# Masked graph attention with output projection, ReLU, residual and layer normalisation

A Trainium2 kernel in raw Bass, and a series of changes to it. Each change is traced through the code, then its result is given.

`project` loops over 16 batches, transposes `x`, and forms q, k and v as three-term products of high and low F32R parts, storing them in `qk_parts` and `v_all`. `attend` runs 8 rounds of 2 batches, 128 query tiles per round, as a software pipeline whose engines each follow the same slot numbering. PE computes scores, transposes, mixing and output projection; DVE adds the mask, takes the row extreme and does the residual and statistics; ACT does the exponentials and part of the PSUM evacuation. GpSimd builds `mask`, scales `prob` rows by `row_inv`, and finishes layer normalisation in `finish`. Rings of 2 or 4 slots hold the tiles, and counting semaphores, most of them read through `until`, order producers and consumers, including Pool instructions among themselves.

## The reference

~~~python
import numpy as np
import jax
import jax.numpy as jnp
def _softmax(x, axis=-1):
    return jax.nn.softmax(x, axis=axis)
def _gelu(x):
    return jax.nn.gelu(x, approximate=True)
def _silu(x):
    return jax.nn.silu(x)
def _sigmoid(x):
    return jax.nn.sigmoid(x)
def _layernorm(x, axis=-1, eps=1e-5):
    m = jnp.mean(x, axis=axis, keepdims=True)
    v = jnp.var(x, axis=axis, keepdims=True)
    return (x - m) / jnp.sqrt(v + eps)
def _scatter_add(tgt, idx, src, axis=0):
    return tgt.at[idx].add(src)
def _segment_sum(src, seg, n):
    return jax.ops.segment_sum(src, seg, n)
kernel_name = 'mk_adj_resnorm_d1_adj_512_bc9177'
def setup_inputs(seed: int = 0):
    np.random.seed(seed)
    _w = jnp.asarray
    def _rec_inputs():
        import jax
        import jax.numpy as jnp
        _gk = jax.random.key(seed)
        x = 7.22e-05 + 1 * jax.random.normal(jax.random.fold_in(_gk, 1), (16, 1024, 512), jnp.float32)
        _w = (1.0 + jnp.arange(1024, dtype=jnp.float32)) ** -0.5
        _w = _w / _w.mean()
        _pij = jnp.clip(0.00390625 * _w[:, None] * _w[None, :], 0.0, 1.0)
        _a = jax.random.uniform(jax.random.fold_in(_gk, 2), (16, 1024, 1024)) < _pij
        adj = _a.astype(jnp.int32)
        return x, adj
    x, adj = _rec_inputs()
    def _L0_gnn_setup():
        import jax, jax.numpy as jnp
        import numpy as np
        EMBED_DIM = 512
        N_HEADS = 8
        HEAD_DIM = EMBED_DIM // N_HEADS
        NEG_INF = -1000000000.0
        key = jax.random.key(seed)
        ks = jax.random.split(key, 10)
        bs, n_agents = (64, 256)
        inputs = jax.random.normal(ks[0], (bs, n_agents, EMBED_DIM), dtype=jnp.float32)
        adj = jax.random.randint(ks[1], (bs, n_agents, n_agents), 0, 2, dtype=jnp.int32)
        s = 1.0 / np.sqrt(EMBED_DIM)
        Wq = jax.random.normal(ks[2], (EMBED_DIM, EMBED_DIM), dtype=jnp.float32) * s
        Wk = jax.random.normal(ks[3], (EMBED_DIM, EMBED_DIM), dtype=jnp.float32) * s
        Wv = jax.random.normal(ks[4], (EMBED_DIM, EMBED_DIM), dtype=jnp.float32) * s
        Wo = jax.random.normal(ks[5], (EMBED_DIM, EMBED_DIM), dtype=jnp.float32) * s
        bq = jnp.zeros((EMBED_DIM,), jnp.float32)
        bk = jnp.zeros((EMBED_DIM,), jnp.float32)
        bv = jnp.zeros((EMBED_DIM,), jnp.float32)
        bo = jnp.zeros((EMBED_DIM,), jnp.float32)
        return {'inputs': inputs, 'adj': adj, 'Wq': Wq, 'bq': bq, 'Wk': Wk, 'bk': bk, 'Wv': Wv, 'bv': bv, 'Wo': Wo, 'bo': bo}
    _L0_gnn_all = _L0_gnn_setup()
    _L0_gnn_in = {k: v for k, v in _L0_gnn_all.items() if k in ('Wq', 'bq', 'Wk', 'bk', 'Wv', 'bv', 'Wo', 'bo', )}
    del _L0_gnn_all
    return {
        "x": x,
        "adj": adj,
        "L0_gnn_Wq": _L0_gnn_in["Wq"],
        "L0_gnn_bq": _L0_gnn_in["bq"],
        "L0_gnn_Wk": _L0_gnn_in["Wk"],
        "L0_gnn_bk": _L0_gnn_in["bk"],
        "L0_gnn_Wv": _L0_gnn_in["Wv"],
        "L0_gnn_bv": _L0_gnn_in["bv"],
        "L0_gnn_Wo": _L0_gnn_in["Wo"],
        "L0_gnn_bo": _L0_gnn_in["bo"],
    }
def reference(x, adj, L0_gnn_Wq, L0_gnn_bq, L0_gnn_Wk, L0_gnn_bk, L0_gnn_Wv, L0_gnn_bv, L0_gnn_Wo, L0_gnn_bo):
    import jax
    import jax.numpy as jnp
    def _L0_gnn_ref(inputs, adj, Wq, bq, Wk, bk, Wv, bv, Wo, bo):
        import jax, jax.numpy as jnp
        import numpy as np
        EMBED_DIM = 512
        N_HEADS = 8
        HEAD_DIM = EMBED_DIM // N_HEADS
        NEG_INF = -1000000000.0
        bs, n, _ = inputs.shape
        q = (inputs @ Wq + bq).reshape(bs, n, N_HEADS, HEAD_DIM)
        k = (inputs @ Wk + bk).reshape(bs, n, N_HEADS, HEAD_DIM)
        v = (inputs @ Wv + bv).reshape(bs, n, N_HEADS, HEAD_DIM)
        logits = jnp.einsum('bqhd,bkhd->bhqk', q, k) / np.sqrt(HEAD_DIM)
        mask = (adj > 0)[:, None, :, :]
        logits = jnp.where(mask, logits, NEG_INF)
        attn = jax.nn.softmax(logits, axis=-1)
        out = jnp.einsum('bhqk,bkhd->bqhd', attn, v).reshape(bs, n, EMBED_DIM)
        out = out @ Wo + bo
        return jax.nn.relu(out)
    x = _layernorm(x + _L0_gnn_ref(x, adj, L0_gnn_Wq, L0_gnn_bq, L0_gnn_Wk, L0_gnn_bk, L0_gnn_Wv, L0_gnn_bv, L0_gnn_Wo, L0_gnn_bo), axis=-1)
    return x
_drawn_inputs = setup_inputs
def setup_inputs(seed=0):
    import zlib
    import numpy as np
    out = dict(_drawn_inputs(seed))
    spreads = {'L0_gnn_bq': (0.0, 0.348),
     'L0_gnn_bk': (0.0, 0.8),
     'L0_gnn_bv': (0.0, 0.1),
     'L0_gnn_bo': (0.0, 0.1)}
    factors = {}
    for name, (base, spread) in spreads.items():
        noise = np.random.default_rng([zlib.crc32(name.encode()), seed]).standard_normal(out[name].shape)
        drawn = base * np.exp(spread * noise) if base else spread * noise
        out[name] = jnp.asarray(drawn.astype(out[name].dtype))
    for name, factor in factors.items():
        out[name] = (out[name] * factor).astype(out[name].dtype)
    return out
~~~

## The kernel

This version passes the check below.

~~~python
import concourse.bass as bass
from concourse import mybir
from contextlib import ExitStack
F32 = mybir.dt.float32
F32R = mybir.dt.float32r
BF16 = mybir.dt.bfloat16
I32 = mybir.dt.int32
ALU = mybir.AluOpType
ACT = mybir.ActivationFunctionType
P = 128
BATCH, N, D = 16, 1024, 512
HEADS = 8
HD = D // HEADS
PAIRS = HEADS // 2
KD = D // P
QT = N // P
HALF = 512
SCALE = HD ** -0.5
MASKED = -1e30
LN_EPS = 1e-5
def project(nc, x, wq, bq, wk, bk, wv, bv, qk_parts, v_all):
    XT_ITEMS, QK_ITEMS, V_ITEMS = QT, 2 * PAIRS * 2, QT
    ITEMS = XT_ITEMS + QK_ITEMS + V_ITEMS
    SPLITS = XT_ITEMS + QK_ITEMS
    BANKS = 8
    with ExitStack() as ctx:
        def sb(name, shape, dt):
            return ctx.enter_context(nc.sbuf_tensor(name, shape, dt))
        def sem(name):
            return ctx.enter_context(nc.semaphore(name))
        w_raw = sb("w_raw", [P, 3, KD, D], F32)
        w_hi = sb("w_hi", [P, 3, KD, D], F32R)
        w_lo = sb("w_lo", [P, 3, KD, D], F32R)
        bias_qk = sb("bias_qk", [P, 2, PAIRS], F32)
        bias_v = sb("bias_v", [P, D], F32)
        ident = sb("ident", [P, P], F32)
        x_in = sb("x_in", [P, QT, D], F32)
        xt_hi = sb("xt_hi", [P, KD, N], F32R)
        xt_lo = sb("xt_lo", [P, KD, N], F32R)
        out_hi = sb("out_hi", [P, 2, N], F32R)
        out_lo = sb("out_lo", [P, 2, N], F32R)
        out_v = sb("out_v", [P, 2, D], F32)
        bank = [ctx.enter_context(nc.psum_tensor(f"bank{n}", [P, HALF], F32)) for n in range(BANKS)]
        w_in = sem("w_in")
        w_hi_done = sem("w_hi_done")
        w_lo_done = sem("w_lo_done")
        ident_zero = sem("ident_zero")
        ident_done = sem("ident_done")
        x_loaded = sem("x_loaded")
        filled = sem("filled")
        hi_done = sem("hi_done")
        emptied = sem("emptied")
        qk_free = [sem(f"qk_free{n}") for n in range(2)]
        v_free = [sem(f"v_free{n}") for n in range(2)]
        block = ctx.enter_context(nc.Block())
        @block.gpsimd
        def _(pool):
            nc.gpsimd.memset(ident[:, :], 0.0).then_inc(ident_zero, 1)
            pool.wait_ge(ident_zero, 1)
            nc.gpsimd.affine_select(out=ident[:, :], in_=ident[:, :], compare_op=ALU.not_equal, fill=1.0,
                                    base=0, pattern=[[-1, P]], channel_multiplier=1).then_inc(ident_done, 1)
            pool.dma_start(x_in[:, :, :], x[0, :, :].rearrange("(t p) d -> p t d", p=P)).then_inc(x_loaded, 16)
            with pool.Fori(1, BATCH) as b:
                pool.wait_ge(filled, b * ITEMS - (ITEMS - XT_ITEMS))
                pool.dma_start(x_in[:, :, :],
                               x[bass.ds(b, 1), :, :].rearrange("o (t p) d -> p (o t) d", p=P)).then_inc(x_loaded, 16)
        @block.sync
        def _(sp):
            for n, w in enumerate((wq, wk, wv)):
                sp.dma_start(w_raw[:, n, :, :], w.rearrange("(k p) n -> p k n", p=P)).then_inc(w_in, 16)
            with nc.allow_non_contiguous_dma(reason="512 bias values, once"):
                for n, v in enumerate((bq, bk)):
                    sp.dma_start(bias_qk[:, n, :], v.rearrange("(g p) -> p g", p=P)).then_inc(w_in, 16)
            sp.dma_start(bias_v[:, :], bv.rearrange("(a n) -> a n", a=1).to_broadcast([P, D])).then_inc(w_in, 16)
            with sp.Fori(0, BATCH) as b:
                for g in range(2 * PAIRS):
                    which, pair = g // PAIRS, g % PAIRS
                    sp.wait_ge(emptied, b * ITEMS + (XT_ITEMS + 2 * g + 2))
                    for part, src in enumerate((out_hi, out_lo)):
                        sp.dma_start(qk_parts[bass.ds(b, 1), 2 * which + part, pair * P:(pair + 1) * P, :]
                                     .rearrange("o p n -> p (o n)").bitcast(F32),
                                     src[:, g % 2, :].bitcast(F32)).then_inc(qk_free[g % 2], 16)
                for t in range(V_ITEMS):
                    sp.wait_ge(emptied, b * ITEMS + (SPLITS + t + 1))
                    sp.dma_start(v_all[bass.ds(b, 1), t * P:(t + 1) * P, :].rearrange("o p n -> p (o n)"),
                                 out_v[:, t % 2, :]).then_inc(v_free[t % 2], 16)
            for n in range(2):
                sp.wait_ge(qk_free[n], 32 + BATCH * PAIRS * 32)
                sp.wait_ge(v_free[n], 16 + BATCH * V_ITEMS // 2 * 16)
        @block.tensor
        def _(pe):
            pe.wait_ge(ident_done, 1)
            pe.wait_ge(w_hi_done, 3)
            pe.wait_ge(w_lo_done, 3)
            def product(out, parts):
                terms = [(a, b, k) for a, b in ((0, 0), (0, 1), (1, 0)) for k in range(KD)]
                for n, (a, b, k) in enumerate(terms):
                    lhs, rhs = parts(a, b, k)
                    last = nc.tensor.matmul(out, lhs, rhs, start=n == 0, stop=n == len(terms) - 1)
                last.then_inc(filled, 1)
            xt, w = (xt_hi, xt_lo), (w_hi, w_lo)
            with pe.Fori(0, BATCH) as b:
                pe.wait_ge(x_loaded, b * 16 + 16)
                for t in range(XT_ITEMS):
                    for k in range(KD):
                        last = nc.tensor.transpose(bank[t][:, k * P:(k + 1) * P], x_in[:, t, k * P:(k + 1) * P],
                                                   ident[:, :])
                    last.then_inc(filled, 1)
                for n in range(QK_ITEMS):
                    item = XT_ITEMS + n
                    which, pair, half = n // (2 * PAIRS), n // 2 % PAIRS, n % 2
                    pe.wait_ge(emptied, b * ITEMS + max(item - BANKS + 1, (half + 1) * XT_ITEMS // 2))
                    product(bank[item % BANKS][:, :],
                            lambda i, j, k: (w[i][:, which, k, pair * P:(pair + 1) * P],
                                             xt[j][:, k, half * HALF:(half + 1) * HALF]))
                for t in range(V_ITEMS):
                    item = SPLITS + t
                    pe.wait_ge(emptied, b * ITEMS + (item - BANKS + 1))
                    product(bank[item % BANKS][:, :],
                            lambda i, j, k: (xt[i][:, k, t * P:(t + 1) * P], w[j][:, 2, k, :]))
                pe.wait_ge(emptied, b * ITEMS + ITEMS)
                pe.nop(nofuse=True)
        @block.scalar
        def _(act):
            for n in range(3):
                act.wait_ge(w_in, 6 * 16)
                nc.scalar.activation(w_hi[:, n, :, :], w_raw[:, n, :, :], ACT.Copy).then_inc(w_hi_done, 1)
            for n in range(2):
                act.nop().then_inc(qk_free[n], 32)
            with act.Fori(0, BATCH) as b:
                for t in range(XT_ITEMS):
                    act.wait_ge(filled, b * ITEMS + (t + 1))
                    nc.scalar.activation(xt_hi[:, :, t * P:(t + 1) * P],
                                         bank[t][:, :].rearrange("p (k n) -> p k n", k=KD),
                                         ACT.Copy).then_inc(hi_done, 1)
                for n in range(QK_ITEMS):
                    item = XT_ITEMS + n
                    g, half = n // 2, n % 2
                    which, pair = g // PAIRS, g % PAIRS
                    if half == 0:
                        act.wait_ge(qk_free[g % 2], b * (PAIRS * 32) + (g // 2 + 1) * 32)
                    act.wait_ge(filled, b * ITEMS + (item + 1))
                    nc.scalar.activation(out_hi[:, g % 2, half * HALF:(half + 1) * HALF], bank[item % BANKS][:, :],
                                         ACT.Identity, bias=bias_qk[:, which, pair:pair + 1]).then_inc(hi_done, 1)
        @block.vector
        def _(dve):
            dve.wait_ge(w_in, 6 * 16)
            for n in range(3):
                dve.wait_ge(w_hi_done, n + 1)
                nc.vector.tensor_tensor(w_lo[:, n, :, :], w_raw[:, n, :, :], w_hi[:, n, :, :].bitcast(F32),
                                        ALU.subtract).then_inc(w_lo_done, 1)
            for n in range(2):
                dve.nop().then_inc(v_free[n], 16)
            with dve.Fori(0, BATCH) as b:
                for t in range(XT_ITEMS):
                    dve.wait_ge(hi_done, b * SPLITS + (t + 1))
                    nc.vector.tensor_tensor(xt_lo[:, :, t * P:(t + 1) * P],
                                            bank[t][:, :].rearrange("p (k n) -> p k n", k=KD),
                                            xt_hi[:, :, t * P:(t + 1) * P].bitcast(F32),
                                            ALU.subtract).then_inc(emptied, 1)
                for n in range(QK_ITEMS):
                    item = XT_ITEMS + n
                    g, half = n // 2, n % 2
                    which, pair = g // PAIRS, g % PAIRS
                    cols = slice(half * HALF, (half + 1) * HALF)
                    dve.wait_ge(hi_done, b * SPLITS + (item + 1))
                    nc.vector.scalar_tensor_tensor(out=out_lo[:, g % 2, cols], in0=bank[item % BANKS][:, :],
                                                   scalar=bias_qk[:, which, pair:pair + 1],
                                                   in1=out_hi[:, g % 2, cols].bitcast(F32),
                                                   op0=ALU.add, op1=ALU.subtract).then_inc(emptied, 1)
                for t in range(V_ITEMS):
                    item = SPLITS + t
                    dve.wait_ge(v_free[t % 2], b * (V_ITEMS // 2 * 16) + (t // 2 + 1) * 16)
                    dve.wait_ge(filled, b * ITEMS + (item + 1))
                    nc.vector.tensor_tensor(out_v[:, t % 2, :], bank[item % BANKS][:, :], bias_v[:, :],
                                            ALU.add).then_inc(emptied, 1)
def attend(nc, x, adj, wo, bo, qk_parts, v_all, out):
    ROUND = 2
    ROUNDS = BATCH // ROUND
    FIRST, LAST = 0, ROUNDS - 1
    BT = HEADS * QT
    TILES = ROUND * BT
    UNIT = 4
    UNITS = TILES // UNIT
    BU = BT // UNIT
    ALL_HEADS = ROUND * HEADS
    ALL_PAIRS = ROUND * PAIRS
    MASKS = ROUND * QT
    OUTS = ROUND * QT
    AHEAD = 3
    TAIL = 16
    CH = UNIT // 2 * P
    RING = 4
    def out_slot(o):
        return (o // QT + 1) * BT + 11 * (o % QT) // 8
    def mask_slot(n):
        return (n // QT - 1) * BT + 4 + 4 * (n % QT)
    def outs_of(r, t, shift=0):
        return [o for o in range(-OUTS if r is not FIRST else 0, OUTS)
                if out_slot(o) + shift == t]
    def masks_of(r, t, shift=0):
        return [n for n in range(QT, MASKS + QT if r is not LAST else MASKS) if mask_slot(n) + shift == t]
    def until(engine, sem, r, per, count):
        if not isinstance(r, int):
            engine.wait_ge(sem, r * per + count)
        elif r * per + count > 0:
            engine.wait_ge(sem, r * per + count)
    def rounds(engine, slot):
        for t in range(-AHEAD, TILES):
            slot(FIRST, t)
        with engine.Fori(1, LAST) as r:
            for t in range(TILES):
                slot(r, t)
        for t in range(TILES + TAIL):
            slot(LAST, t)
    def there(r, n, per):
        return not (r is FIRST and n < 0) and not (r is LAST and n >= per)
    with ExitStack() as ctx:
        def sb(name, shape, dt):
            return ctx.enter_context(nc.sbuf_tensor(name, shape, dt))
        def pb(name, shape, dt):
            return ctx.enter_context(nc.psum_tensor(name, shape, dt))
        def sem(name):
            return ctx.enter_context(nc.semaphore(name))
        wo_hi = sb("wo_hi", [P, 2, PAIRS, D], F32R)
        wo_lo = sb("wo_lo", [P, 2, PAIRS, D], F32R)
        bias_o = sb("bias_o", [P, D], F32)
        ident = sb("ident2", [P, P], F32)
        q_stack = sb("q_stack", [P, 2, N], F32R)
        k_hi = sb("k_hi", [P, 2, N], F32R)
        k_lo = sb("k_lo", [P, 2, N], F32R)
        v_pair = sb("v_pair", [P, 2, QT, P], F32)
        adj_in = sb("adj_in", [P, 2, N], I32)
        mask = sb("mask", [P, ROUND, QT, N], BF16)
        prob = sb("prob", [P, RING, N], F32)
        wo_raw = prob[:, 0:2, :].rearrange("p a (g n) -> p (a g) n", g=2)
        neg_max = sb("neg_max", [P, RING], F32)
        row_sum = sb("row_sum", [P, RING], F32)
        row_inv = sb("row_inv", [P, RING], F32)
        prob_t = sb("prob_t", [P, 2, QT, 2, CH], F32)
        att_hi = sb("att_hi", [P, PAIRS, 2, 2, CH], F32R)
        att_lo = sb("att_lo", [P, PAIRS, 2, 2, CH], F32R)
        x_res = sb("x_res", [P, RING, D], F32)
        y = sb("y", [P, D], F32)
        z = sb("z", [P, RING, D], F32)
        stats = sb("stats", [P, 6], F32)
        mean_var = sb("mean_var", [P, RING, 2], F32)
        half_power = sb("half_power", [P, 1], F32)
        var_eps = sb("var_eps", [P, 1], F32)
        neg_mean = sb("neg_mean", [P, 1], F32)
        inv_std = sb("inv_std", [P, 1], F32)
        score = [pb(f"score{n}", [P, N], F32) for n in range(2)]
        turned = [pb(f"turned{n}", [P, HALF], F32) for n in range(2)]
        mixed = pb("mixed", [P, HALF], F32)
        outp = pb("outp", [P, HALF], F32)
        wo_in = sem("wo_in")
        wo_hi_done = sem("wo_hi_done")
        wo_lo_done = sem("wo_lo_done")
        ident_zero = sem("ident2_zero")
        ident_done = sem("ident2_done")
        head_in = [sem(f"head_in{n}") for n in range(2)]
        v_in = [sem(f"v_in{n}") for n in range(2)]
        adj_in_done = [sem(f"adj_in_done{n}") for n in range(2)]
        x_in = [sem(f"x_in{n}") for n in range(RING)]
        edges_made = sem("edges_made")
        masks_made = sem("masks_made")
        scored = sem("scored")
        masked = sem("masked")
        exped = sem("exped")
        inverted = sem("inverted")
        normed = sem("normed")
        transposed = sem("transposed")
        kept = [sem("kept_low"), sem("kept_high")]
        mixed_done = sem("mixed_done")
        att_hi_done = sem("att_hi_done")
        att_done = sem("att_done")
        projected = sem("projected")
        biased = sem("biased")
        summed = sem("summed")
        stat_done = sem("stat_done")
        ready = sem("ready")
        var_done = sem("var_done")
        std_done = sem("std_done")
        finished = sem("finished")
        z_free = [sem(f"z_free{n}") for n in range(RING)]
        block = ctx.enter_context(nc.Block())
        def batch_rows(t, r, n):
            b = r * ROUND + n // QT
            where = slice(b, b + 1) if isinstance(b, int) else bass.ds(b, 1)
            q = n % QT
            return t[where, q * P:(q + 1) * P, :].rearrange("o p n -> p (o n)")
        @block.sync
        def _(sp):
            for n in range(2):
                if n:
                    sp.wait_ge(wo_lo_done, n)
                for h in range(2):
                    sp.dma_start(wo_raw[h * HD:(h + 1) * HD, :, :],
                                 wo.rearrange("(g two p) n -> two p g n", two=2, p=HD)[(h + n) % 2, :, :, :]
                                 ).then_inc(wo_in, 16)
            sp.dma_start(bias_o[:, :], bo.rearrange("(a n) -> a n", a=1).to_broadcast([P, D])).then_inc(wo_in, 16)
            def load_head(r, h):
                until(sp, scored, r, TILES, (h - 1) * QT)
                sp.nop(nofuse=True)
                b, rows = r * ROUND + h // HEADS, slice(h % HEADS * HD, (h % HEADS + 1) * HD)
                where = slice(b, b + 1) if isinstance(b, int) else bass.ds(b, 1)
                for dst, parts in ((q_stack, (0, 1)), (k_hi, (2, 2)), (k_lo, (3, 3))):
                    for n, part in enumerate(parts):
                        sp.dma_start(dst[n * HD:(n + 1) * HD, h % 2, :].bitcast(F32),
                                     qk_parts[where, part, rows, :].rearrange("o p n -> p (o n)").bitcast(F32)
                                     ).then_inc(head_in[h % 2], 16)
            def load_v(r, pair):
                until(sp, mixed_done, r, UNITS, (pair - 1) * 4)
                sp.nop(nofuse=True)
                b, cols = r * ROUND + pair // PAIRS, slice(pair % PAIRS * P, (pair % PAIRS + 1) * P)
                where = slice(b, b + 1) if isinstance(b, int) else bass.ds(b, 1)
                sp.dma_start(v_pair[:, pair % 2, :, :],
                             v_all[where, :, cols].rearrange("o (t p) d -> p (o t) d", p=P)
                             ).then_inc(v_in[pair % 2], 16)
            def load_adj(r, n):
                until(sp, masks_made, r, MASKS, n - 1)
                sp.nop(nofuse=True)
                sp.dma_start(adj_in[:, n % 2, :], batch_rows(adj, r, n)).then_inc(adj_in_done[n % 2], 16)
            def load_x(r, o):
                until(sp, summed, r, OUTS, o - (RING - 1))
                sp.nop(nofuse=True)
                sp.dma_start(x_res[:, o % RING, :], batch_rows(x, r, o)).then_inc(x_in[o % RING], 16)
            def store(r, o):
                until(sp, finished, r, OUTS, o + 1)
                sp.nop(nofuse=True)
                sp.dma_start(batch_rows(out, r, o), z[:, o % RING, :]).then_inc(z_free[o % RING], 16)
            load_adj(FIRST, 0)
            load_head(FIRST, 0)
            for n in range(1, QT):
                load_adj(FIRST, n)
            load_v(FIRST, 0)
            def slot(r, t):
                h, pair = (t + AHEAD) // QT + 1, (t - UNIT) // (2 * QT) + 1
                if (t + AHEAD) % QT == 0 and there(r, h, ALL_HEADS):
                    load_head(r, h)
                if (t - UNIT) % (2 * QT) == 0 and there(r, pair, ALL_PAIRS):
                    load_v(r, pair)
                for n in masks_of(r, t, -3):
                    load_adj(r, n)
                for o in outs_of(r, t, -3):
                    load_x(r, o)
                for o in outs_of(r, t, 3):
                    store(r, o)
            rounds(sp, slot)
            for n in range(RING):
                sp.wait_ge(z_free[n], 16 + ROUNDS * OUTS // RING * 16)
        @block.gpsimd
        def _(pool):
            nc.gpsimd.memset(ident[:, :], 0.0).then_inc(ident_zero, 1)
            pool.wait_ge(ident_zero, 1)
            nc.gpsimd.affine_select(out=ident[:, :], in_=ident[:, :], compare_op=ALU.not_equal, fill=1.0,
                                    base=0, pattern=[[-1, P]], channel_multiplier=1).then_inc(ident_done, 1)
            nc.gpsimd.memset(half_power[:, :], -0.5).then_inc(ident_done, 1)
            def make_mask(r, n):
                until(pool, adj_in_done[n % 2], r, MASKS // 2 * 16, (n // 2 + 1) * 16)
                until(pool, masked, r, TILES, (n // QT - 1) * BT)
                pool.nop(nofuse=True)
                where = mask[:, n // QT % 2, n % QT, :]
                nc.gpsimd.tensor_scalar(where, adj_in[:, n % 2, :], 1.0, 0.0, ALU.min, ALU.max).then_inc(edges_made, 1)
                until(pool, edges_made, r, MASKS, n + 1)
                pool.nop(nofuse=True)
                nc.gpsimd.tensor_scalar(where, where, -MASKED, MASKED, ALU.mult, ALU.add).then_inc(masks_made, 1)
            def normalise(r, t):
                until(pool, inverted, r, TILES, t + 1)
                pool.nop(nofuse=True)
                nc.gpsimd.tensor_scalar(prob[:, t % RING, :], prob[:, t % RING, :],
                                        row_inv[:, t % RING:t % RING + 1], 1.0,
                                        ALU.mult, ALU.mult).then_inc(normed, 1)
            def finish(r, o):
                until(pool, ready, r, OUTS, o + 1)
                until(pool, finished, r, OUTS, o)
                pool.nop(nofuse=True)
                nc.gpsimd.tensor_scalar(var_eps[:, :], mean_var[:, o % RING, 1:2], LN_EPS, None,
                                        ALU.add).then_inc(var_done, 1)
                nc.gpsimd.tensor_scalar(neg_mean[:, :], mean_var[:, o % RING, 0:1], -1.0, None,
                                        ALU.mult).then_inc(var_done, 1)
                until(pool, var_done, r, 2 * OUTS, 2 * (o + 1))
                nc.gpsimd.tensor_tensor(inv_std[:, :], var_eps[:, :], half_power[:, :], ALU.pow).then_inc(std_done, 1)
                until(pool, std_done, r, OUTS, o + 1)
                pool.nop(nofuse=True)
                nc.gpsimd.tensor_scalar(z[:, o % RING, :], z[:, o % RING, :], neg_mean[:, :], inv_std[:, :],
                                        ALU.add, ALU.mult).then_inc(finished, 1)
            pool.wait_ge(ident_done, 2)
            for n in range(4):
                make_mask(FIRST, n)
            def slot(r, t):
                for o in outs_of(r, t, 1):
                    finish(r, o)
                if there(r, t + AHEAD - 1, TILES):
                    normalise(r, t + AHEAD - 1)
                if r is FIRST and 4 <= t + AHEAD + 3 < QT:
                    make_mask(r, t + AHEAD + 3)
                for n in masks_of(r, t):
                    make_mask(r, n)
            rounds(pool, slot)
        @block.tensor
        def _(pe):
            pe.wait_ge(ident_done, 2)
            pe.wait_ge(wo_lo_done, 2)
            def scores(r, t):
                h, q = t // QT, t % QT
                buf = h % 2
                if q == 0:
                    until(pe, head_in[buf], r, ALL_HEADS // 2 * 96, (h // 2 + 1) * 96)
                until(pe, masked, r, TILES, t - 1)
                for n, k in enumerate((k_hi, k_lo)):
                    for half in range(2):
                        cols = slice(half * HALF, (half + 1) * HALF)
                        last = nc.tensor.matmul(score[t % 2][:, cols], q_stack[:, buf, q * P:(q + 1) * P],
                                                k[:, buf, cols], start=n == 0, stop=n == 1)
                last.then_inc(scored, 1)
            def turn(r, t):
                until(pe, normed, r, TILES, t + 1)
                for half in range(2):
                    until(pe, kept[half], r, TILES, t)
                    for n in range(4):
                        k = half * 4 + n
                        last = nc.tensor.transpose(turned[half][:, n * P:(n + 1) * P],
                                                   prob[:, t % RING, k * P:(k + 1) * P], ident[:, :])
                    last.then_inc(transposed, 1)
            def mix(r, u, part):
                h = u * UNIT // QT
                pair = h // 2
                if part == 0:
                    if u % 4 == 0:
                        until(pe, v_in[pair % 2], r, ALL_PAIRS // 2 * 16, (pair // 2 + 1) * 16)
                    for half in range(2):
                        until(pe, kept[half], r, TILES, (u + 1) * UNIT)
                    until(pe, att_done, r, UNITS, u)
                for k in (2 * part, 2 * part + 1):
                    for n in range(2):
                        chunk = n if h % 2 == 0 else 1 - n
                        last = nc.tensor.matmul(mixed[n * HD:(n + 1) * HD, 0:CH],
                                                v_pair[:, pair % 2, k, h % 2 * HD:(h % 2 + 1) * HD],
                                                prob_t[:, u % 2, k, chunk, :], start=k == 0, stop=k == QT - 1)
                if part == UNIT - 1:
                    last.then_inc(mixed_done, 1)
            def project_out(r, o):
                q = o % QT
                of_head, chunk, off = q // 4, q % 4 // 2, q % 2 * P
                until(pe, att_done, r, UNITS, (o // QT + 1) * BU - 1 + of_head)
                until(pe, biased, r, OUTS, o)
                att, w = (att_hi, att_lo), (wo_hi, wo_lo)
                terms = [(a, c, g) for a, c in ((0, 0), (0, 1), (1, 0)) for g in range(PAIRS)]
                for n, (a, c, g) in enumerate(terms):
                    last = nc.tensor.matmul(outp[:, :], att[a][:, g, of_head, chunk, off:off + P],
                                            w[c][:, chunk, g, :], start=n == 0, stop=n == len(terms) - 1)
                last.then_inc(projected, 1)
            def slot(r, t):
                u, part = t // UNIT - 1, t % UNIT
                if there(r, t + AHEAD, TILES):
                    scores(r, t + AHEAD)
                if t >= 0 and there(r, t, TILES):
                    turn(r, t)
                if there(r, u, UNITS):
                    mix(r, u, part)
                for o in outs_of(r, t):
                    project_out(r, o)
            rounds(pe, slot)
        def turned_out(half, t):
            in_unit = t % UNIT
            off = in_unit % 2 * P
            return prob_t[:, t // UNIT % 2, half * 4:half * 4 + 4, in_unit // 2, off:off + P]
        def att_part(att, u, n):
            h = u * UNIT // QT
            chunk = n if h % 2 == 0 else 1 - n
            return att[n * HD:(n + 1) * HD, h % HEADS // 2, u % 2, chunk, :]
        @block.scalar
        def _(act):
            for n in range(2):
                act.wait_ge(wo_in, 32 if n == 0 else 80)
                nc.scalar.activation(wo_hi[:, n, :, :], wo_raw[:, :, :], ACT.Copy).then_inc(wo_hi_done, 1)
            def exponential(r, t):
                until(act, masked, r, TILES, t + 1)
                nc.scalar.activation(prob[:, t % RING, :], prob[:, t % RING, :], ACT.Exp,
                                     bias=neg_max[:, t % RING:t % RING + 1], scale=-1.0,
                                     accum_out=row_sum[:, t % RING:t % RING + 1]).then_inc(exped, 1)
            def keep_low(r, t):
                until(act, transposed, r, 2 * TILES, 2 * t + 1)
                if t % UNIT == 0:
                    until(act, mixed_done, r, UNITS, t // UNIT - 1)
                nc.scalar.activation(turned_out(0, t), turned[0][:, :].rearrange("p (k n) -> p k n", k=4),
                                     ACT.Copy).then_inc(kept[0], 1)
            def att_high(r, u):
                until(act, mixed_done, r, UNITS, u + 1)
                if u % BU < 2:
                    until(act, projected, r, OUTS, (u // BU - 1) * QT + (u % 2 + 1) * 4)
                for n in range(2):
                    nc.scalar.activation(att_part(att_hi, u, n), mixed[n * HD:(n + 1) * HD, 0:CH],
                                         ACT.Copy).then_inc(att_hi_done, 1)
            def slot(r, t):
                u = t // UNIT - 2
                if t % UNIT == 0 and there(r, u, UNITS):
                    att_high(r, u)
                if there(r, t + AHEAD - 1, TILES):
                    exponential(r, t + AHEAD - 1)
                if t >= 0 and there(r, t, TILES):
                    keep_low(r, t)
            rounds(act, slot)
        @block.vector
        def _(dve):
            for n in range(2):
                dve.wait_ge(wo_in, 32 if n == 0 else 80)
                dve.wait_ge(wo_hi_done, n + 1)
                nc.vector.tensor_tensor(wo_lo[:, n, :, :], wo_raw[:, :, :], wo_hi[:, n, :, :].bitcast(F32),
                                        ALU.subtract).then_inc(wo_lo_done, 1)
            def mask_and_max(r, t):
                j, q = t // BT, t % QT
                if t % BT < QT:
                    until(dve, masks_made, r, MASKS, j * QT + q + 1)
                until(dve, scored, r, TILES, t + 1)
                until(dve, transposed, r, 2 * TILES, 2 * (t - (RING - 1)))
                dve.nop(nofuse=True)
                nc.vector.tensor_tensor_reduce(out=prob[:, t % RING, :], in0=score[t % 2][:, :],
                                               in1=mask[:, j % 2, q, :], scale=-SCALE, scalar=3e38,
                                               op0=ALU.add, op1=ALU.min,
                                               accum_out=neg_max[:, t % RING:t % RING + 1]).then_inc(masked, 1)
            def invert(r, t):
                until(dve, exped, r, TILES, t + 1)
                nc.vector.reciprocal(row_inv[:, t % RING:t % RING + 1],
                                     row_sum[:, t % RING:t % RING + 1]).then_inc(inverted, 1)
            def keep_high(r, t):
                until(dve, transposed, r, 2 * TILES, 2 * t + 2)
                if t % UNIT == 0:
                    until(dve, mixed_done, r, UNITS, t // UNIT - 1)
                nc.vector.tensor_copy(turned_out(1, t), turned[1][:, :].rearrange("p (k n) -> p k n", k=4)
                                      ).then_inc(kept[1], 1)
            def att_low(r, u):
                until(dve, att_hi_done, r, 2 * UNITS, 2 * (u + 1))
                for n in range(2):
                    last = nc.vector.tensor_tensor(att_part(att_lo, u, n), mixed[n * HD:(n + 1) * HD, 0:CH],
                                                   att_part(att_hi, u, n).bitcast(F32), ALU.subtract)
                last.then_inc(att_done, 1)
            def add_norm(r, o):
                until(dve, projected, r, OUTS, o + 1)
                nc.vector.tensor_tensor(y[:, :], outp[:, :], bias_o[:, :], ALU.add).then_inc(biased, 1)
                until(dve, biased, r, OUTS, o + 1)
                until(dve, x_in[o % RING], r, OUTS // RING * 16, (o // RING + 1) * 16)
                until(dve, z_free[o % RING], r, OUTS // RING * 16, (o // RING + 1) * 16)
                nc.vector.scalar_tensor_tensor(out=z[:, o % RING, :], in0=y[:, :], scalar=0.0,
                                               in1=x_res[:, o % RING, :],
                                               op0=ALU.max, op1=ALU.add).then_inc(summed, 1)
                until(dve, summed, r, OUTS, o + 1)
                nc.vector.bn_stats(out=stats[:, :], in_=z[:, o % RING, :]).then_inc(stat_done, 1)
                until(dve, stat_done, r, OUTS, o + 1)
                dve.nop(nofuse=True)
                nc.vector.bn_aggr(out=mean_var[:, o % RING, :], in_=stats[:, :]).then_inc(ready, 1)
            for n in range(RING):
                dve.nop().then_inc(z_free[n], 16)
            def slot(r, t):
                u = t // UNIT - 2
                if t % UNIT == 0 and there(r, u, UNITS):
                    att_low(r, u)
                if there(r, t + AHEAD, TILES):
                    mask_and_max(r, t + AHEAD)
                if there(r, t + AHEAD - 1, TILES):
                    invert(r, t + AHEAD - 1)
                if t >= 0 and there(r, t, TILES):
                    keep_high(r, t)
                for o in outs_of(r, t):
                    add_norm(r, o)
            rounds(dve, slot)
def build(nc, x, adj, wq, bq, wk, bk, wv, bv, wo, bo, out):
    qk_parts = nc.dram_tensor("qk_parts", (BATCH, 4, D, N), F32R, kind="Internal").ap()
    v_all = nc.dram_tensor("v_all", (BATCH, N, D), F32, kind="Internal").ap()
    project(nc, x, wq, bq, wk, bk, wv, bv, qk_parts, v_all)
    attend(nc, x, adj, wo, bo, qk_parts, v_all, out)
_INS = ['x', 'adj', 'L0_gnn_Wq', 'L0_gnn_bq', 'L0_gnn_Wk', 'L0_gnn_bk', 'L0_gnn_Wv', 'L0_gnn_bv', 'L0_gnn_Wo',
        'L0_gnn_bo']
def kernel(**inputs):
    import numpy as _np
    import concourse.bacc as _bacc
    from concourse import mybir as _mybir
    from concourse.bass_utils import run_bass_kernel_spmd as _run
    nc = _bacc.Bacc("TRN2", target_bir_lowering=False, num_devices=1)
    arrays, args = {}, []
    for name in _INS:
        a = _np.ascontiguousarray(inputs[name])
        arrays[f"in_{name}_dram"] = a
        args.append(nc.dram_tensor(f"in_{name}_dram", a.shape, _mybir.dt.from_np(a.dtype), kind="ExternalInput").ap())
    out = nc.dram_tensor("out_0_dram", (BATCH, N, D), _mybir.dt.float32, kind="ExternalOutput").ap()
    build(nc, *args, out)
    r = _run(nc, [arrays], core_ids=[0])
    return r.results[0]["out_0_dram"]
~~~

## The check

Each version is built for the chip and then run in the instruction-level simulator with its race detector on. The run must end, and the outputs must be finite and agree with the reference within bounds. A version can fail by a data race (a PSUM bank conflict among them), a semaphore race, a deadlock, NaN or inf, wrong values, a read of memory that it has not written, or a refusal by the build. The simulator fills memory that was never written with NaN and refuses most reads of bytes that still belong to an earlier tile.

## Change 1, to the kernel above

~~~diff
--- before.py
+++ after.py
@@ -360,11 +360,8 @@
                 until(pool, adj_in_done[n % 2], r, MASKS // 2 * 16, (n // 2 + 1) * 16)
                 until(pool, masked, r, TILES, (n // QT - 1) * BT)
                 pool.nop(nofuse=True)
-                where = mask[:, n // QT % 2, n % QT, :]
-                nc.gpsimd.tensor_scalar(where, adj_in[:, n % 2, :], 1.0, 0.0, ALU.min, ALU.max).then_inc(edges_made, 1)
-                until(pool, edges_made, r, MASKS, n + 1)
-                pool.nop(nofuse=True)
-                nc.gpsimd.tensor_scalar(where, where, -MASKED, MASKED, ALU.mult, ALU.add).then_inc(masks_made, 1)
+                nc.gpsimd.tensor_scalar(mask[:, n // QT % 2, n % QT, :], adj_in[:, n % 2, :], 0.0, MASKED,
+                                        ALU.is_le, ALU.mult).then_inc(masks_made, 1)
             def normalise(r, t):
                 until(pool, inverted, r, TILES, t + 1)
                 pool.nop(nofuse=True)
~~~

In `make_mask`, the clamp of `adj_in` into `mask` and the in-place affine step after it, with the `edges_made` wait between them, become one `tensor_scalar` using `ALU.is_le` and `ALU.mult`. Two things are to be checked: whether the new expression gives every adjacency value the additive term `mask_and_max` needs, and whether `masks_made` still counts each finished `mask` tile and released `adj_in` slot once.

The reference treats `adj > 0` as an edge. The new step compares `adj_in` with 0.0 by `ALU.is_le`, giving 0 for an edge and 1 otherwise, and multiplies by `MASKED`, which is -1e30. An edge becomes a (negative) zero, and anything else becomes -1e30 rounded to BF16. `mask_and_max` combines it by `op0=ALU.add`, so an edge's score is unchanged and every other score is absorbed into one common value. A row without edges then has equal entries, which gives the reference's uniform softmax. The additive term is right for both adjacency values.

The diff removes the increment and the wait of `edges_made` together. `masks_made` rises by 1 on the one remaining instruction, which both reads `adj_in[:, n % 2, :]` and writes the final tile. `mask_and_max` waits for `j * QT + q + 1`, so its own tile is counted. `load_adj` for tile n waits for `n - 1`, which covers tile n-2, the last user of that slot. A `mask` slot is still rewritten only after `masked` reaches `r * TILES` plus `(n // QT - 1) * BT`. The counting holds too.

Verdict: it passes the check.

Result: the version passed the check.

## Change 2, on top of change 1

~~~diff
--- before.py
+++ after.py
@@ -247,7 +247,6 @@
         mean_var = sb("mean_var", [P, RING, 2], F32)
         half_power = sb("half_power", [P, 1], F32)
         var_eps = sb("var_eps", [P, 1], F32)
-        neg_mean = sb("neg_mean", [P, 1], F32)
         inv_std = sb("inv_std", [P, 1], F32)
         score = [pb(f"score{n}", [P, N], F32) for n in range(2)]
         turned = [pb(f"turned{n}", [P, HALF], F32) for n in range(2)]
@@ -262,7 +261,6 @@
         v_in = [sem(f"v_in{n}") for n in range(2)]
         adj_in_done = [sem(f"adj_in_done{n}") for n in range(2)]
         x_in = [sem(f"x_in{n}") for n in range(RING)]
-        edges_made = sem("edges_made")
         masks_made = sem("masks_made")
         scored = sem("scored")
         masked = sem("masked")
@@ -370,18 +368,15 @@
                                         ALU.mult, ALU.mult).then_inc(normed, 1)
             def finish(r, o):
                 until(pool, ready, r, OUTS, o + 1)
-                until(pool, finished, r, OUTS, o)
                 pool.nop(nofuse=True)
                 nc.gpsimd.tensor_scalar(var_eps[:, :], mean_var[:, o % RING, 1:2], LN_EPS, None,
                                         ALU.add).then_inc(var_done, 1)
-                nc.gpsimd.tensor_scalar(neg_mean[:, :], mean_var[:, o % RING, 0:1], -1.0, None,
-                                        ALU.mult).then_inc(var_done, 1)
-                until(pool, var_done, r, 2 * OUTS, 2 * (o + 1))
+                until(pool, var_done, r, OUTS, o + 1)
                 nc.gpsimd.tensor_tensor(inv_std[:, :], var_eps[:, :], half_power[:, :], ALU.pow).then_inc(std_done, 1)
                 until(pool, std_done, r, OUTS, o + 1)
                 pool.nop(nofuse=True)
-                nc.gpsimd.tensor_scalar(z[:, o % RING, :], z[:, o % RING, :], neg_mean[:, :], inv_std[:, :],
-                                        ALU.add, ALU.mult).then_inc(finished, 1)
+                nc.gpsimd.tensor_scalar(z[:, o % RING, :], z[:, o % RING, :], mean_var[:, o % RING, 0:1],
+                                        inv_std[:, :], ALU.subtract, ALU.mult).then_inc(finished, 1)
             pool.wait_ge(ident_done, 2)
             for n in range(4):
                 make_mask(FIRST, n)
~~~

`finish` drops its `finished` wait and `neg_mean`, subtracts the mean straight from `mean_var`, and counts `var_done` once per tile; the unused `edges_made` goes too. Two things are to be checked: whether each `mean_var` slot keeps its tile's mean until the last `tensor_scalar` has read it, and whether `inv_std` is rewritten only after the previous tile's last `tensor_scalar` has read it.

`mean_var` has `RING` = 4 slots, so the writer after tile 0 in slot 0 is `bn_aggr` of tile 4. In `add_norm`, that tile first waits on `z_free[o % RING]` for (4 // 4 + 1) * 16 = 32. The `dve.nop()` primes 16, and the other 16 come from tile 0's store. `store` issues that DMA only after `finished` reaches 1, and `finished` is raised by the last `tensor_scalar`, the one that reads the mean. The slot keeps its mean until then; the same waits order every later pair four tiles apart.

`ALU.pow` writes `inv_std` after `var_done` reaches `r * 16 + o + 1`. Only the `var_eps` step raises it, once per tile, and that step is queued behind the previous tile's last `tensor_scalar`. The GPSIMD page of the Trainium skill says a Q7 core starts an instruction once its share of the one before is finished, and completion needs all eight cores. So this wait covers the earlier read of `inv_std`. The old `var_eps` was read by a `pow` already awaited through `std_done`.

Verdict: it passes the check.

Result: the version passed the check.

## Change 3, on top of change 2

~~~diff
--- before.py
+++ after.py
@@ -261,6 +261,7 @@
         v_in = [sem(f"v_in{n}") for n in range(2)]
         adj_in_done = [sem(f"adj_in_done{n}") for n in range(2)]
         x_in = [sem(f"x_in{n}") for n in range(RING)]
+        edges_made = sem("edges_made")
         masks_made = sem("masks_made")
         scored = sem("scored")
         masked = sem("masked")
@@ -358,8 +359,11 @@
                 until(pool, adj_in_done[n % 2], r, MASKS // 2 * 16, (n // 2 + 1) * 16)
                 until(pool, masked, r, TILES, (n // QT - 1) * BT)
                 pool.nop(nofuse=True)
-                nc.gpsimd.tensor_scalar(mask[:, n // QT % 2, n % QT, :], adj_in[:, n % 2, :], 0.0, MASKED,
-                                        ALU.is_le, ALU.mult).then_inc(masks_made, 1)
+                where = mask[:, n // QT % 2, n % QT, :]
+                nc.gpsimd.tensor_scalar(where, adj_in[:, n % 2, :], 1.0, 0.0, ALU.min, ALU.max).then_inc(edges_made, 1)
+                until(pool, edges_made, r, MASKS, n + 1 - QT)
+                pool.nop(nofuse=True)
+                nc.gpsimd.tensor_scalar(where, where, -MASKED, MASKED, ALU.mult, ALU.add).then_inc(masks_made, 1)
             def normalise(r, t):
                 until(pool, inverted, r, TILES, t + 1)
                 pool.nop(nofuse=True)
~~~

`make_mask` returns to two `tensor_scalar` steps through `where`, with `edges_made` declared again and its wait set at `n + 1 - QT`. Two things are to be checked: whether the second step reads `where` only after the first step's write of that tile is complete, and whether `masks_made` reaches each count only when that `mask` tile is final and its `adj_in` slot has been read.

`make_mask(FIRST, 0)` is called before any slot runs, with `FIRST` equal to 0. In `until`, an integer round emits a wait only under `elif r * per + count > 0`. Here `per` is 16 and `count` is `n + 1 - QT` = 0 + 1 - 8 = -7, so no wait is emitted. What stands between the step that writes `where` and the step that reads it is `pool.nop(nofuse=True)`, which waits on nothing here.

The Trainium skill's GPSIMD page says consecutive Pool instructions are no barrier between Q7 cores, and that a write is complete when its data has landed in SBUF, not when it is pushed. The second step thus reads the `mask` tile without being ordered after the first step's write: a data race at the first tile. Tiles 1 to 7 also get no wait, and from tile 8 the count n - 7 covers the clamps only through tile n - 8.

`masks_made` is raised once per tile by the second step, queued behind the clamp, so `adj_in` has been read when `load_adj` counts it. The tile it announces, however, rests on the unordered read.

Verdict: it fails with a data race.

Result: the version failed with a data race.

~~~text
RaceCondition: Single-core race (core 0)
READ(mask) without proper synchronization with prior op WRITE(mask) which is Pool instruction #28, but this READ is only synchronized with Pool instructions through #26.
Prior Instruction I-2443 :  PL TensorScalarPtr out=[dt.bfloat16@mask_set:[[16384, 128], [1, 1024]]] in=[dt.int32@adj_in_set:[[2048, 128], [1, 1024]], 1, 0] op0=AluOpType.min reverse0=False op1=AluOpType.max reverse1=False apply_transpose=False is_tensor_scalar_addr=False is_scalar_tensor_tensor=False is_tensor_tensor_scan=False negate_second_output=False  update:S[edges_made]++1
[cut]
~~~
